# A change to a kernel

A Trainium2 kernel in raw Bass. Each change is traced through the code before it is run; then its result is given, and at the end why.

## The inputs

From the reference program:

~~~python
kernel_name = 'mk_gnn_resnorm_d2_gnn_r8_7746ac'
_drawn_inputs = setup_inputs
def setup_inputs(seed: int=0):
    np.random.seed(seed)
    _w = jnp.asarray
    def _rec_inputs():
        import jax
        import jax.numpy as jnp
        _gk = jax.random.key(seed)
        x = -0.0002117 + 1 * jax.random.normal(jax.random.fold_in(_gk, 1), (12500, 256), jnp.float32)
        src = jax.random.randint(jax.random.fold_in(_gk, 2), (200000,), 0, 12500, jnp.int32)
        dst = jax.random.randint(jax.random.fold_in(_gk, 3), (200000,), 0, 12500, jnp.int32)
        _o = jnp.argsort(dst, stable=True)
        src = src[_o]
        dst = dst[_o]
        return (x, src, dst)
    x, src, dst = _rec_inputs()
    def _L0_gnn_setup():
        import jax, jax.numpy as jnp
        import numpy as np
        N, D_DIM, K, R = (12500, 256, 4, 16)
        E_RAND = 200000
        ETA, LAM, C = (0.5, 0.1, 0.5)
        key = jax.random.key(seed)
        k1, k2, k3, k4 = jax.random.split(key, 4)
        Z = jax.random.normal(k1, (N, D_DIM), jnp.float32)
        U = jax.random.normal(k2, (K, D_DIM, R), jnp.float32) / np.float32(np.sqrt(D_DIM))
        Dmat = jax.random.normal(k3, (D_DIM, D_DIM), jnp.float32) / np.float32(np.sqrt(D_DIM))
        head_w = jnp.ones((K,), jnp.float32) / K
        rnd = jax.random.randint(k4, (2, E_RAND), 0, N)
        loops = jnp.stack([jnp.arange(N), jnp.arange(N)])
        edge_index = jnp.concatenate([rnd, loops], axis=1)
        return {'Z': Z, 'U': U, 'Dmat': Dmat, 'head_w': head_w, 'edge_index': edge_index}
    _L0_gnn_all = _L0_gnn_setup()
    _L0_gnn_in = {k: v for k, v in _L0_gnn_all.items() if k in ('U', 'Dmat', 'head_w')}
    del _L0_gnn_all
    def _L1_gnn_setup():
        import jax, jax.numpy as jnp
        import numpy as np
        N, IN_CH, HEADS, OUT_CH, E = (6250, 256, 4, 64, 100000)
        key = jax.random.key(seed)
        k1, k2, k3, k4, k5 = jax.random.split(key, 5)
        x = jax.random.normal(k1, (N, IN_CH), dtype=jnp.float32)
        edge_index = jax.random.randint(k2, (2, E), 0, N, dtype=jnp.int64)
        bw = float(np.sqrt(6.0 / (IN_CH + HEADS * OUT_CH)))
        ba = float(np.sqrt(6.0 / (HEADS + OUT_CH)))
        weight = jax.random.uniform(k3, (IN_CH, HEADS * OUT_CH), jnp.float32, -bw, bw)
        attn_l = jax.random.uniform(k4, (HEADS, OUT_CH), jnp.float32, -ba, ba)
        attn_r = jax.random.uniform(k5, (HEADS, OUT_CH), jnp.float32, -ba, ba)
        return {'x': x, 'edge_index': edge_index, 'weight': weight, 'attn_l': attn_l, 'attn_r': attn_r}
    _L1_gnn_all = _L1_gnn_setup()
    _L1_gnn_in = {k: v for k, v in _L1_gnn_all.items() if k in ('weight', 'attn_l', 'attn_r')}
    del _L1_gnn_all
    return {'x': x, 'src': src, 'dst': dst, 'L0_gnn_U': _L0_gnn_in['U'], 'L0_gnn_Dmat': _L0_gnn_in['Dmat'], 'L0_gnn_head_w': _L0_gnn_in['head_w'], 'L1_gnn_weight': _L1_gnn_in['weight'], 'L1_gnn_attn_l': _L1_gnn_in['attn_l'], 'L1_gnn_attn_r': _L1_gnn_in['attn_r']}
def setup_inputs(seed=0):
    import zlib
    import numpy as np
    out = dict(_drawn_inputs(seed))
    spreads = {'L0_gnn_head_w': (0.25, 0.6)}
    factors = {'L0_gnn_U': 2.913}
    for name, (base, spread) in spreads.items():
        noise = np.random.default_rng([zlib.crc32(name.encode()), seed]).standard_normal(out[name].shape)
        drawn = base * np.exp(spread * noise) if base else spread * noise
        out[name] = jnp.asarray(drawn.astype(out[name].dtype))
    for name, factor in factors.items():
        out[name] = (out[name] * factor).astype(out[name].dtype)
    return out
~~~

## The kernel

This version passes the check below. Parts that the changes do not touch are left out, as marked.

~~~python
from contextlib import ExitStack
import numpy as np
import concourse.bass as bass
from concourse import mybir
from concourse.alu_op_type import AluOpType as ALU
F32 = mybir.dt.float32
I32 = mybir.dt.int32
BF16 = mybir.dt.bfloat16
ACT = mybir.ActivationFunctionType
AX_X = mybir.AxisListType.X
P = 128
N = 12500
E = 200000
D = 256
DC = D // P
K, R = 4, 16
KR = K * R
H, O = 4, 64
HO = H * O
NT = -(-N // P)
ET = -(-E // P)
LASTN = N - (NT - 1) * P
B = 32
S = -(-(ET + NT) // P) * P
SG = S // P
NB = S // B
REAL = ET + NT - 1
G = 8
NG = B // G
RING = 4 * G
EG = -(-ET // G)
# ... lines 32 to 38 stand in the diff
NEG = -1e30
PAD = P * (NT + 2)
ETA, LAM, EPS = 0.5, 0.1, 1e-5
T7 = 7
NG7 = NT // T7
# ... lines 44 to 47 left out
YB = 4
ROOM = NT * D + 64
# ... lines 50 to 55 left out
SCAN_PARTS = tuple((c, min(c + CH, AW)) for c in range(0, AW, CH))
assert NT % YT == 0 and NY == NB - 3 and G == 2 * Q
assert NG7 // 2 == 7 and NT % (2 * T7) == 0 and S % (2 * B) == 0 and ET + NT <= S and E % P in (0, 64)
def spread(ap, axis, n):
    shape = list(ap.shape)
# ... lines 61 to 67 stand in the diff
    def loop(self, i, per):
        self.base, self.n, self.i, self.per = self.base + self.n, 0, i, per
# ... lines 70 to 75 left out
def program(nc, x, xT, src_rows, dst_rows, u, dmat, head_w, weight, attn_l, attn_r, out):
    ctx = ExitStack()
    with ctx:
        def sb(name, shape, dt=F32):
            return ctx.enter_context(nc.sbuf_tensor(name, shape, dt))
        def sem(name):
            return ctx.enter_context(nc.semaphore(name))
        reset_rows = nc.dram_tensor("reset_rows", (S, P), F32).ap()
        z_table = nc.dram_tensor("z_table", (NT * P, KR), F32).ap()
        xmz_table = nc.dram_tensor("xmz_table", (NT * P, D), F32).ap()
        x1_table = nc.dram_tensor("x1_table", (NT * P, D), F32).ap()
        arena = sb("arena", [P, ROOM])
        at = [0]
        def part(width):
            a = arena[:, at[0]:at[0] + width]
# ... lines 91 to 103 stand in the diff
        ulast = oflat[:, S:2 * S]
        keeprow = ulast[0:1, :]
# ... lines 106 to 111 left out
        srcf = srcf_flat.rearrange("p (g e) -> p g e", e=P)
        ulo = diag[:, 0:S // 2].bitcast(BF16).rearrange("p (g n) -> p g n", n=P)
# ... lines 114 to 120 stand in the diff
        walk = xto_flat[:, S:2 * S].rearrange("p (g n) -> p g n", n=P)
        walk_i = xto_flat[:, S:2 * S].bitcast(I32)
        walk_j = xto_flat[:, 2 * S:2 * S + NB * NG].bitcast(I32)
# ... lines 124 to 131 stand in the diff
        arow = tspace[32:33, :]
        irow = tspace[64:65, :]
# ... lines 134 to 136 left out
        didx = sb("didx", [P, 2, B])
# ... lines 138 to 154 left out
        x1T = sb("x1T", [P, 2, D])
        x1T_row = x1T[0:1, :, :].rearrange("a r d -> a (r d)")
        needs = x1T[64:65, :, :].rearrange("a r d -> a (r d)")[:, 0:2 * NB * NG].bitcast(I32)
# ... lines 158 to 170 left out
        ident_b = sb("ident_b", [P, P], BF16)
        iota_b = sb("iota_b", [P, P], BF16)
# ... lines 173 to 179 stand in the diff
            assert xat[0] <= 2 * T7 * D
            return a
        prod = xpart(G * KR).rearrange("p (j c) -> p j c", j=G)
        fwd0, fwd, rev0, rev, xexp, eexp = [xpart(P) for _ in range(6)]
# ... lines 184 to 190 stand in the diff
        assert yat + S // 2 <= 2 * T7 * D
        dspace = sb("dspace", [P, 2, YT, D])
# ... lines 193 to 200 left out
        mz = sb("mz", [P, DC, D])
        w3 = sb("w3", [KR, D])
        wtmp = gs
        agn = sb("agn", [P, 2, T7, KR])
        agn_flat = agn[:, :, :, :].rearrange("p h t c -> p (h t c)")
        shift, corner = agn_flat[:, YT * D:YT * D + P], agn_flat[:, YT * D + P:YT * D + 2 * P]
        logits = agn_flat[:, YT * D:YT * D + 2 * P].rearrange("p (h q) -> p h q", h=2)
        xq = [a.rearrange("p t d -> p (t d)").rearrange("p (c n) -> p c n", c=DC) for a in (xin[:, 0], xin[:, 1], xTb[:, 0], xTb[:, 1])]
        xmz = agn[:, :, :, :].rearrange("p h t c -> p (h t c)")[:, 0:YT * D]
        rec = agn[:, :, :, :].rearrange("p h t c -> p (h t c)")[:, 0:NT * K].rearrange("p (t k) -> p t k", k=K)
        lastcol = sb("lastcol", [P, SG + 1])
        aT = [sslot[0:KR, 0:T7 * P].bitcast(F32), tspace[0:KR, 0:T7 * P].bitcast(F32)]
# ... lines 213 to 219 left out
        xmz_buf = [xto[:, 0, :, 0:D], xto[:, 1, :, 0:D], xin[:, 0], xin[:, 1], xTb[:, 0], xTb[:, 1]]
        psum = [ctx.enter_context(nc.psum_tensor(f"bank{i}", [P, 512], F32)) for i in range(8)]
        sum_ps = psum[0:2]
        same_row = psum[0][:, Q * AW:Q * AW + CH * (B + 1)]
        same = same_row.rearrange("p (c j) -> p c j", c=CH)
        tr_ps = [p[:, :].bitcast(BF16) for p in psum[2:4]]
        zd_ps = psum[4:6]
        mid_ps, row_ps = psum[6], psum[7]
        gT_bank = [psum[0], psum[1], psum[6], psum[7]]
# ... lines 229 to 235 stand in the diff
        iotas, consts, ones_set = sem("iotas"), sem("consts"), sem("ones_set")
        v_step = sem("v_step")
# ... lines 238 to 243 left out
        zf_ps, zf_copied = sem("zf_ps"), sem("zf_copied")
        prep_ps, prep_read, prep_exp = sem("prep_ps"), sem("prep_read"), sem("prep_exp")
        idx_ready = sem("idx_ready")
        gathered = [[sem(f"gathered{h}{g}") for g in range(NG)] for h in range(2)]
# ... lines 248 to 250 left out
        ends_ready, ends_row = sem("ends_ready"), sem("ends_row")
        carry_ready, carry_col = sem("carry_ready"), sem("carry_col")
# ... lines 253 to 260 stand in the diff
        last_stored = [sem(f"last_stored{i}") for i in range(3)]
        resets_in = [sem(f"resets_in{h}") for h in range(2)]
# ... lines 263 to 265 left out
        x2_in = [sem(f"x2_in{i}") for i in range(NG7)]
# ... lines 267 to 279 left out
        def rows_of(table, t, n):
            return table[bass.ds(t * P, n * P), :].rearrange("(t p) c -> p t c", p=P)
# ... lines 282 to 287 left out
        def _(sp):
# ... lines 289 to 296 left out
            for g in range(NG7):
# ... lines 298 to 306 left out
                sp.wait_ge(zf_copied, g + 1)
                sp.dma_start(rows_of(z_table, g * T7, T7), zf[:, g * T7:(g + 1) * T7, :]).then_inc(z_out[g // T7], 16)
# ... lines 309 to 311 left out
            def copy_steps(b, h, g, uses):
                start = type(b) is int and b < 2
                if not start:
                    sp.wait_ge(sums_ps, (B // Q) * (b - 2) + (B // Q // NG) * (g + 1))
# ... lines 316 to 345 left out
            def load_tiles(n, h):
                sp.dma_start(xe[:, h, :, :], xT[:, :, bass.ds(n * YT * P, YT * P)].rearrange("c p n -> p c n")).then_inc(xe_in[h], 16)
            def turn(b, h, uses, store, load):
# ... lines 349 to 357 left out
                for g in range(2, NG):
                    copy_steps(b, h, g, uses)
            for g in range(2, NG):
# ... lines 361 to 363 left out
            for g in range(NG):
                copy_steps(1, 1, g, 1)
            with nc.sync.Fori(1, NB // 2 - 2) as i:
                for h in range(2):
                    turn(2 * i + h, h, i + 1, True, True)
            for b in range(NB - 4, NB):
                turn(b, b % 2, b // 2 + 1, b - 2 < NY, b - 1 < NY)
            def load_rows(g):
                if g == NG7 - 1:
# ... lines 373 to 375 left out
                    sp.dma_start(x1[:, g * T7:(g + 1) * T7, :], rows_of(x, g * T7, T7)).then_inc(x2_in[g], 16)
            def load_xmz(g):
# ... lines 378 to 396 stand in the diff
            sp.wait_ge(last_stored[2], B // 2)
            for g in range(4, XB):
                load_xmz(g)
            for g in range(NG7):
                if g + XB < NG7:
# ... lines 402 to 414 left out
        def _(pool):
# ... lines 416 to 418 left out
            for g in range(SG):
                pool.indirect_dma_start(dst_step[:, g, :], None, dst_rows,
                                        bass.IndirectOffsetOnAxis(ap=istep_i[:, g:g + 1], axis=0)).then_inc(dst_gathered, 16)
            nc.gpsimd.iota(arow, [[0, S // NSPARE], [1, NSPARE]], base=NT + 1, channel_multiplier=0).then_inc(iotas, 1)
            pool.wait_ge(idx_ready, 1)
            for i in range(2):
                pool.wait_ge(z_out[i], 16 * T7)
            for q in range(EG):
# ... lines 427 to 430 left out
                if q >= 4:
                    pool.wait_ge(copied, pool.value_load(frees[0:1, q - 4:q - 3], min_val=1, max_val=NB * NG))
                    nc.gpsimd.nop(nofuse=True)
                for e in range(q * G, min((q + 1) * G, ET)):
                    pool.indirect_dma_start(ring[:, e % RING, :], None, z_table,
                                            bass.IndirectOffsetOnAxis(ap=sslot[:, e:e + 1], axis=0)).then_inc(tiles_in[q % 2], 16)
# ... lines 437 to 439 left out
            for g in range(NG):
                _, tiles = nc.values_load_multi_w_load_instructions(
# ... lines 442 to 449 left out
            for g in range(NG):
                _, tiles = nc.values_load_multi_w_load_instructions(
# ... lines 452 to 456 left out
                for u in range(g * G, (g + 1) * G):
                    if stored_by(u) == 1:
                        if u >= NSPARE:
                            pool.wait_ge(last_stored[1], u // NSPARE)
                        nc.gpsimd.tensor_copy(acc[:, bass.ds(tiles[u % G], 1), :].rearrange("p a c -> p (a c)"), state[:, :, 1 + u]
                                              ).then_inc(last_stored[1], 1)
            for g in range(NG7):
                pool.wait_ge(rec_ready, 1 if g < 2 else 2)
                a = acc[:, g * T7:(g + 1) * T7, 0:KR].rearrange("p t (k r) -> p t k r", r=R)
                nc.gpsimd.tensor_tensor(a, a, spread(rec[:, g * T7:(g + 1) * T7, :].rearrange("p t (k a) -> p t k a", a=1), 3, R),
                                        ALU.mult).then_inc(agn_ready, 1)
            pool.wait_ge(table_out, 16 * NG7)
            for n in range(NT):
# ... lines 470 to 472 left out
                pool.indirect_dma_start(xin[:, h, t, :], None, x1_table,
                                        bass.IndirectOffsetOnAxis(ap=src1[:, n:n + 1], axis=0)).then_inc(rows_in[h][t], 16)
                pool.indirect_dma_start(xTb[:, h, t, :], None, x1_table,
                                        bass.IndirectOffsetOnAxis(ap=dst1[:, n:n + 1], axis=0)).then_inc(rows_in[h][t], 16)
        @block.vector
        def _(dve):
# ... lines 479 to 482 left out
            V.memset(spare_col[:, 0:1], 1.0)
            V.memset(ones[:, :], 1.0).then_inc(v_step, 1)
# ... lines 485 to 491 stand in the diff
            V.tensor_copy(iota_b[:, :], iota_i[:, :])
            V.tensor_copy(iota_row[:, :], iota_i[:, :]).then_inc(v_step, 1)
# ... lines 494 to 498 left out
            V.tensor_scalar(pno[:, 2:3], stepno[:, 0:1], float(P - 1), None, ALU.subtract).then_inc(v_step, 1)
            dve.wait_ge(v_step, vn.next())
            V.tensor_scalar(ident[:, :], iota_row[:, :], pno[:, 0:1], None, ALU.is_equal)
            V.tensor_scalar(ident_b[:, :], iota_row[:, :], pno[:, 0:1], None, ALU.is_equal)
            V.tensor_scalar(shift[:, :], iota_row[:, :], pno[:, 1:2], None, ALU.is_equal)
            V.tensor_scalar(corner[:, :], iota_row[:, :], pno[:, 2:3], None, ALU.is_equal)
# ... lines 505 to 516 left out
            V.tensor_tensor(uhi, spread(istep[:, :].rearrange("p (g a) -> p g a", a=1), 2, SG),
                            spread(iota_row[:, 0:SG].rearrange("p (a n) -> p a n", a=1), 1, SG), ALU.is_equal)
            for g in range(SG):
                last = V.tensor_scalar(ulo[:, g, :], iota_b[:, :], lastt[:, g:g + 1], None, ALU.is_equal)
# ... lines 521 to 526 left out
            V.tensor_tensor(istep[:, :], istep[:, :], psum[5][:, P:P + SG], ALU.subtract).then_inc(v_step, 1)
# ... lines 528 to 531 left out
            V.tensor_tensor(tstep[:, :], stepno[:, :], istep[:, :], ALU.subtract).then_inc(v_step, 1)
# ... lines 533 to 537 left out
            def table_out_of_psum(table, p0, p1):
                for g in range(0, SG, 4):
# ... lines 540 to 554 stand in the diff
            V.tensor_copy(walk[:, :, 64:96], spread(istep[:, :].rearrange("p (g a) -> p g a", a=1), 2, 32))
            V.tensor_copy(walk[:, :, 96:P], spread(lastt_i[:, :].rearrange("p (g a) -> p g a", a=1), 2, 32)).then_inc(rows_made, 1)
# ... lines 557 to 598 left out
            V.tensor_tensor(cont[:, :, 1:P], dloc[:, :, 1:P], dloc[:, :, 0:P - 1], ALU.is_equal)
            V.tensor_tensor(cont[:, :, 0], dloc[:, :, 0], plast[:, :], ALU.is_equal).then_inc(v_step, 1)
            dve.wait_ge(v_step, vn.next())
# ... lines 602 to 609 stand in the diff
            V.memset(keeprow[0:1, 0:1], 0.0)
            V.tensor_tensor(keeprow[0:1, 1:S], trow[0:1, 1:S], trow[0:1, 0:S - 1], ALU.is_equal).then_inc(keeprow_ready, 1)
# ... lines 612 to 618 left out
            V.tensor_tensor(other, other, here, ALU.subtract).then_inc(v_step, 1)
            dve.wait_ge(v_step, vn.next())
            V.tensor_tensor(other, other, stays[:, :, 1:B], ALU.mult).then_inc(v_step, 1)
            dve.wait_ge(v_step, vn.next())
# ... lines 623 to 635 stand in the diff
            dve.wait_ge(weights_in, 16 * 5)
            V.tensor_reduce(hsum[0:1, 0:1], hw[0:1, 0, :], AX_X, ALU.max).then_inc(v_step, 1)
            dve.wait_ge(v_step, vn.next())
            V.tensor_scalar(hw[0:1, 1, :], hw[0:1, 0, :], hsum[0:1, 0:1], None, ALU.subtract).then_inc(prep_read, 1)
# ... lines 640 to 650 left out
            V.tensor_tensor(mz[:, :, :].rearrange("p c d -> p (c d)"), dm[:, :, :].rearrange("p c d -> p (c d)"), psum[6][:, :], ALU.subtract).then_inc(v_step, 1)
# ... lines 652 to 668 left out
            V.tensor_copy(w3[:, :], psum[4][0:KR, 0:D]).then_inc(prep_read, 1)
# ... lines 670 to 677 left out
            def copy_indices(b, h):
                V.tensor_copy(didx[:, h, :], dslot[:, bass.ds(b * B, B)]).then_inc(v_step, 1)
                dve.wait_ge(v_step, vn.next())
            def make_onehot(b, h, g, reused):
# ... lines 682 to 688 stand in the diff
                here = G if not (type(b) is int and b == NB - 1) else min(G, REAL - b * B - g * G)
                dve.wait_ge(gathered[h][g], 16 * (G * (uses - 1) + here))
                V.tensor_tensor(prod[:, :, :], zs[:, h, g * G:(g + 1) * G, 0:KR],
                                zd_ps[g % 2][:, :].rearrange("p (j c) -> p j c", j=G), ALU.mult).then_inc(zd_used, 1)
                dve.wait_ge(zd_used, NG * b + g + 1)
                last = V.tensor_reduce(logits[:, h, g * G * K:(g + 1) * G * K], prod[:, :, :].rearrange("p j (k r) -> p (j k) r", r=R),
                                       AX_X, ALU.add)
                if g == NG - 1:
# ... lines 697 to 702 left out
            def begin_scan(b):
                dve.wait_ge(keep_ready, b + 1)
                for c0, c1, r in ((0, KR, R), (KR, AW, 1)):
# ... lines 706 to 710 left out
                dve.wait_ge(sums_copied, (b + 1) * (B // Q))
            def scan_parts(to, parts):
                for c0, c1 in parts:
                    part_done = V.tensor_tensor_scan(to[:, c0:c1, :].rearrange("p c j -> p (c j)"), same_row[:, 0:(c1 - c0) * (B + 1)],
# ... lines 715 to 726 left out
            def period(b, h, uses, reused=True, more=True):
                first = type(b) is int and b == 0
# ... lines 729 to 779 left out
                V.tensor_tensor(ratio[0:1, 0, :], ratio[0:1, 0, :], back[0:1, 0:K], ALU.subtract)
# ... lines 781 to 785 left out
                V.tensor_tensor(xexp, mid_ps[:, 0:P], rev, ALU.subtract).then_inc(x_ready, 1)
                if not first and more:
                    scan_steps(b - 1, type(b) is int and b == 1)
                dve.wait_ge(et_ready, b + 1)
                V.tensor_copy(zs[:, h, :, KR:AW], mid_ps[:, 0:P].rearrange("p (j k) -> p j k", k=K)).then_inc(weights_read, 1)
                dve.wait_ge(weights_read, b + 1)
                def weigh(g):
# ... lines 793 to 820 stand in the diff
            copy_indices(0, 0)
            for g in range(NG):
# ... lines 823 to 825 left out
            with nc.vector.Fori(1, NB // 2 - 1) as i:
# ... lines 827 to 829 left out
                vn.end(NB // 2 - 2)
            period(NB - 2, 0, NB // 2)
            period(NB - 1, 1, NB // 2, more=False)
            begin_scan(NB - 1)
            dve.wait_ge(state_stored, B * (NB - 2))
            scan_parts(state, SCAN_PARTS).then_inc(scan_done, 1)
            b, n = NB - 1, 0
            for g in range(NG):
                _, tiles = nc.values_load_multi_w_load_instructions(
# ... lines 839 to 843 left out
                for u in range(g * G, (g + 1) * G):
                    if stored_by(u) == 2:
                        if n >= 2:
                            dve.wait_ge(last_stored[2], n - 1)
                        V.tensor_copy(acc[:, bass.ds(tiles[u % G], 1), :].rearrange("p a c -> p (a c)"), state[:, :, 1 + u]
# ... lines 849 to 854 left out
            for t0, t1 in ((0, 2 * T7), (2 * T7, NT)):
                V.tensor_scalar(rec[:, t0:t1, :], acc[:, t0:t1, KR:AW], 1e-16, None, ALU.add).then_inc(v_step, 1)
# ... lines 857 to 872 left out
            for k in range(NT + 6):
                if k < NT:
                    g, t = k // T7, k % T7
                    if t == 0:
                        dve.wait_ge(x2_in[g], 16 if g < NG7 - 1 else 32)
                        dve.wait_ge(xmz_in[g % XB], 16 * (g // XB + 1))
                    dve.wait_ge(y_ps, k + 1)
                    if t not in ADDED_BY_PE:
                        b = xmz_buf[g % XB][:, t, :]
                        V.tensor_tensor(b, psum[2 + k % YB][:, 0:D], b, ALU.add).then_inc(y_summed, 1)
# ... lines 883 to 909 left out
            def attend_group(g, n0, n1):
# ... lines 911 to 918 left out
                V.tensor_tensor(z, z, spread(lmax[:, 0:m, 0:1], 2, H), ALU.subtract).then_inc(lg_ready, 1)
# ... lines 920 to 928 left out
                for t0 in range(0, m, 2):
                    ts = slice(t0, min(t0 + 2, m))
# ... lines 931 to 936 left out
                for t0 in range(0, m, 2):
                    ts = slice(t0, min(t0 + 2, m))
# ... lines 939 to 954 left out
            dve.wait_ge(table_out, 16 * NG7)
# ... lines 956 to 960 left out
        def _(pe):
            T = nc.tensor
            def steps_of(b, g):
                _, tiles = nc.values_load_multi_w_load_instructions(
# ... lines 965 to 967 left out
            def project_group(g):
                pe.wait_ge(x_in[g % 4], 16 * (g // 4 + 1))
                if g >= 4:
                    pe.wait_ge(zf_copied, g - 3)
# ... lines 972 to 979 left out
            def count_ends():
# ... lines 981 to 987 left out
                T.matmul(psum[5][:, P:P + SG], ones_b[:, :], ends_b[:, :], start=True, stop=True).then_inc(count_ps, 1)
# ... lines 989 to 1016 left out
            T.matmul(psum[7][:, 0:SG], corner[:, :], lastcol[:, 0:SG], start=False, stop=True).then_inc(plast_ready, 1)
# ... lines 1018 to 1020 left out
            for g in range(10, NG7):
                project_group(g)
            pe.wait_ge(keeprow_ready, 1)
            for n in range(0, S, 512):
                m = min(512, S - n)
                T.matmul(psum[4 + n // 512][:, 0:m], ones[0:1, :], keeprow[0:1, n:n + m], start=True, stop=True).then_inc(bcast_ready, 1)
            pe.wait_ge(tab_read, 7)
            T.transpose(psum[4][:, 0:P], okrow[:, 0, :], ident[:, :]).then_inc(tab_ps, 1)
            pe.wait_ge(weights_in, 16 * 5)
            pe.wait_ge(tab_read, 8)
            T.matmul(psum[7][:, :], ones[0:1, :], attn[0:1, :], start=True, stop=True)
            for a in range(DC):
                for c in range(DC):
                    T.matmul(psum[4][:, a * D:(a + 1) * D], dm[:, c, a * P:(a + 1) * P], dm[:, c, :], start=(c == 0), stop=(c == DC - 1))
            pe.wait_ge(prep_read, 2)
            T.matmul(psum[5][:, 0:K], ones[0:1, :], hw[0:1, 1, :], start=True, stop=True).then_inc(prep_ps, 1)
            pe.wait_ge(prep_read, 3)
            for a in range(DC):
                for c in range(DC):
                    last = T.matmul(psum[6][:, a * D:(a + 1) * D], gs[:, c, a * P:(a + 1) * P], dm[:, c, :], start=(c == 0), stop=(c == DC - 1))
            last.then_inc(prep_ps, 1)
            pe.wait_ge(prep_read, 5)
            for c in range(DC):
                last = T.matmul(psum[4][0:KR, 0:D], wur[:, c, :, :].rearrange("p k r -> p (k r)"), mz[:, c, :], start=(c == 0), stop=(c == DC - 1))
            last.then_inc(prep_ps, 1)
            pe.wait_ge(prep_read, 6)
            def transpose_onehots(b, h, g):
                if g >= 2 or not (type(b) is int and b == 0):
# ... lines 1049 to 1055 stand in the diff
                if g >= 2 or not (type(b) is int and b == 0):
# ... lines 1057 to 1078 stand in the diff
                    if more:
                        transpose_onehots(b + 1, 1 - h, g)
                def multiply_x(t):
                    for c in range(DC):
                        last = T.matmul(zd_ps[1][:, t * D:(t + 1) * D], xe[:, 1 - h, c, t * P:(t + 1) * P], mz[:, c, :],
# ... lines 1084 to 1087 left out
                T.transpose(mid_ps[:, 0:P], logits[:, h, :], ident[:, :]).then_inc(lt_ready, 1)
                pe.wait_ge(ends_ready, b + 1)
                T.matmul(row_ps[0:1, 0:P], fwd0[:, P - 1:P], ident[:, :], start=True, stop=True)
                T.matmul(row_ps[0:1, P:2 * P], inmin[:, :], ident[:, :], start=True, stop=True)
                T.matmul(row_ps[0:1, 2 * P:3 * P], resets[:, h, 0:1], ident[:, :], start=True, stop=True).then_inc(ends_row, 1)
                next_transposes(0)
                pe.wait_ge(carry_ready, b + 1)
                T.matmul(row_ps[:, 384:385], carry[0:1, 0:P], ones[0:1, 0:1], start=True, stop=True).then_inc(carry_col, 1)
                next_transposes(1)
                pe.wait_ge(heads_ready, b + 1)
                T.matmul(row_ps[0:1, 0:P], rev0[:, 0:1], ident[:, :], start=True, stop=True).then_inc(heads_row, 1)
                next_transposes(2)
                pe.wait_ge(back_ready, b + 1)
                T.matmul(row_ps[:, 385:386], backx[0:1, :], ones[0:1, 0:1], start=True, stop=True).then_inc(back_col, 1)
# ... lines 1102 to 1106 left out
                T.transpose(mid_ps[:, 0:P], eexp, ident[:, :]).then_inc(et_ready, 1)
                pe.wait_ge(ratio_ready, b + 1)
                T.matmul(row_ps[:, 386:386 + K], ones[0:1, :], ratio[0:1, 1, :], start=True, stop=True).then_inc(scale_ready, 1)
# ... lines 1110 to 1120 left out
                if more:
                    expand(b + 1, 3)
# ... lines 1123 to 1129 stand in the diff
            period(1, 1, 1)
            with nc.tensor.Fori(1, NB // 2 - 1) as i:
                for h in range(2):
                    period(2 * i + h, h, i + h)
            period(NB - 2, 0, dense=False)
            period(NB - 1, 1, more=False, dense=False)
            def transpose_sums(g):
# ... lines 1137 to 1139 left out
                T.nop(nofuse=True)
                for t in range(T7):
                    last = T.transpose(psum[t // 4][0:KR, (t % 4) * P:(t % 4 + 1) * P], acc[:, g * T7 + t, 0:KR], ident[:, :])
                    if t in (3, T7 - 1):
                        last.then_inc(aT_ps, 1)
            pe.wait_ge(scan_done, NB)
# ... lines 1146 to 1150 left out
            for n in range(NT):
# ... lines 1152 to 1160 left out
                last = T.matmul(psum[2 + n % YB][:, 0:D], aT[g % 2][:, t * P:(t + 1) * P], w3[:, :], start=True, stop=not by_pe)
                if by_pe:
                    if t == ADDED_BY_PE[0]:
                        pe.wait_ge(xmz_in[g % XB], 16 * (g // XB + 1))
                    last = T.matmul(psum[2 + n % YB][:, 0:D], ident[:, :], xmz_buf[g % XB][:, t, :], start=False, stop=True)
                last.then_inc(y_ps, 1)
                if t == (1 if g == 0 else 0) and g < NG7 - 1:
                    transpose_sums(g + 1)
            def transpose_rows(n):
# ... lines 1170 to 1173 left out
                for a, rows_of_tile in enumerate((xin, xTb)):
                    for c in range(DC):
                        last = T.transpose(gT_bank[n % GB][:, (a * DC + c) * P:(a * DC + c + 1) * P], rows_of_tile[:, h, t, c * P:(c + 1) * P], ident[:, :])
                last.then_inc(gT_ps, 1)
            def project_rows(n):
# ... lines 1179 to 1181 left out
                to = psum[2 + n % YB]
                for c in range(DC):
                    T.matmul(to[:, 0:XW], gT[:, n % GB, (DC + c) * P:(DC + c + 1) * P], wx[:, c, 0:XW], start=(c == 0), stop=False)
                for c in range(DC):
                    last = T.matmul(to[:, HO:XW], gT[:, n % GB, c * P:(c + 1) * P], wx[:, c, XW:WW], start=False, stop=(c == DC - 1))
# ... lines 1187 to 1193 left out
        def _(act):
            A = nc.scalar
# ... lines 1196 to 1218 stand in the diff
                _, tiles = nc.values_load_multi_w_load_instructions(
                    arow[0:1, bass.ds(b * B + g * G, G)], engines=[mybir.EngineType.Activation], min_val=0, max_val=NT + NSPARE,
# ... lines 1221 to 1225 left out
                for u in range(g * G, (g + 1) * G):
                    if u >= NSPARE:
                        act.wait_ge(state_stored, B * b + u - NSPARE + 1)
                    A.activation(acc[:, bass.ds(tiles[u % G], 1), :].rearrange("p a c -> p (a c)"), state[:, :, 1 + u], ACT.Copy
                                 ).then_inc(state_stored, 1)
            def copy_onehots(b, h, g):
                if not (type(b) is int and b == 0):
                    act.wait_ge(zd_ready, NG * (b - 1) + g + 1)
                act.wait_ge(oneT_ps, NG * b + g + 1)
                if g == 0:
                    A.activation(first_col[:, h:h + 1], tr_ps[0][:, 0:1], ACT.Copy)
                A.activation(onehotT[:, g * G:(g + 1) * G, :].rearrange("p j e -> p (j e)"), tr_ps[g % 2][:, :], ACT.Copy).then_inc(oneT_ready, 1)
            def copy_keeps(b):
                A.activation(same[:, :, 1:B + 1], spread(keep[:, bass.ds(b * B, B)].rearrange("p (a j) -> p a j", a=1), 1, CH),
                             ACT.Copy).then_inc(keep_ready, 1)
            def copy_sums(b, first):
                if not first:
                    act.wait_ge(scan_done, b)
                for q in range(B // Q):
                    act.wait_ge(sums_ps, (B // Q) * b + q + 1)
                    A.activation(sums[:, :, 1 + q * Q:1 + (q + 1) * Q].rearrange("p c j -> p j c"),
                                 sum_ps[q % 2][:, 0:Q * AW].rearrange("p (j c) -> p j c", c=AW), ACT.Copy).then_inc(sums_copied, 1)
                    if q == B // Q - 2:
                        copy_keeps(b)
            def period(b, h, more=True, dense=True):
                first = type(b) is int and b == 0
# ... lines 1252 to 1263 left out
                A.activation(eexp, xexp, ACT.Exp, scale=float(R) ** -0.5).then_inc(e_ready, 1)
                A.activation(ratio[0:1, 1, :], ratio[0:1, 0, :], ACT.Exp, scale=float(R) ** -0.5).then_inc(ratio_ready, 1)
                if more:
                    copy_onehots(b + 1, 1 - h, 3)
                if dense:
# ... lines 1269 to 1271 left out
                    A.activation(xmz, zd_ps[1][:, :], ACT.Copy, bias=-ETA * LAM).then_inc(xmz_copied, 1)
# ... lines 1273 to 1287 left out
            for g in range(NG):
                _, tiles = nc.values_load_multi_w_load_instructions(
# ... lines 1290 to 1301 left out
            def root(g, h, m, variance, ready):
                act.wait_ge(variance, g + 1)
                A.activation(rstd[:, h, 0:m, 0], rstd[:, h, 0:m, 2], ACT.Sqrt).then_inc(ready, 1)
            def copy_sums_T(g):
                if g >= 2:
                    act.wait_ge(y_ps, (g - 1) * T7)
                for q in range(2):
                    act.wait_ge(aT_ps, 2 * g + q + 1)
                    n = 4 if q == 0 else T7 - 4
                    A.activation(aT[g % 2][:, q * 4 * P:(q * 4 + n) * P], psum[q][0:KR, 0:n * P], ACT.Copy).then_inc(aT_ready, 1)
# ... lines 1312 to 1322 left out
            def copy_rows_T(n):
# ... lines 1324 to 1326 left out
                A.activation(gT[:, n % GB, :], gT_bank[n % GB][:, :], ACT.Copy).then_inc(gT_ready, 1)
            def copy_xt(n, g, n0):
# ... lines 1329 to 1331 left out
                A.activation(xto[:, g % 2, n - n0, 0:XW], psum[2 + n % YB][:, 0:XW], ACT.Copy).then_inc(xt1_copied, 1)
            def exp_logits(g, n0, n1):
                act.wait_ge(lg_ready, g + 1)
                z = lg[:, g % 2, 0:n1 - n0, :]
                A.activation(z, z, ACT.Exp).then_inc(lg_exp, 1)
# ... lines 1337 to 1381 left out
~~~

## The check

Each version is built for the chip and then run in the instruction-level simulator with its race detector on. The run must end, and the outputs must be finite and agree with the reference within bounds. A version can fail by a data race, a semaphore race, a deadlock, NaN or inf, wrong values, a read of memory that it has not written, or a refusal by the build. The simulator fills memory that was never written with NaN and refuses most reads of bytes that still belong to an earlier tile. The race detector takes semaphore waits and drains, with what follows from them, as order. Queue order serves between TensorE's matmuls and transposes, except in the row-tile case below; on another engine it does not order a compute instruction's write after an earlier compute instruction's read, whatever the distance. It also counts as data races, when nothing orders them, two engines on one PSUM bank and 32-partition quadrant, reads included; two matmuls from different row tiles of one tiling mode into one bank and quadrant; and two Pool instructions in which different Q7 cores both read or both write the same 16 partitions, the cores being counted from each operand's start partition. A wait on an engine's compute instruction covers its earlier compute instructions. Most reads of SBUF or PSUM bytes last written under another tensor's name are refused, padding included.

## Change 1, to the kernel above

~~~diff
--- before.py
+++ after.py
@@ -32,7 +32,6 @@
 LAST_EG = ET - (EG - 1) * G
 Q = 4
 NSPARE = 4
-ZP = 3
 AW = KR + K
 XW = HO + H
 WW = XW + H
@@ -61,7 +60,7 @@
     shape[axis] = n
     return ap.broadcast_to(shape)
 def top(ap):
-    return ap.bitcast(BF16).rearrange("p j (c two) -> p j c two", two=2)[:, :, :, 1]
+    return ap.bitcast(BF16).rearrange("p (c two) -> p c two", two=2)[:, :, 1]
 class Count:
     def __init__(self):
         self.base, self.n, self.i, self.per = 0, 0, None, 0
@@ -91,13 +90,14 @@
             at[0] += width
             assert at[0] <= ROOM
             return a
-        z3 = part((NT + 1) * ZP * KR // 2).bitcast(BF16).rearrange("p (t s c) -> p t s c", s=ZP, c=KR)
+        zf = part((NT + 1) * KR).rearrange("p (t c) -> p t c", c=KR)
         zs = part(2 * B * AW).rearrange("p (h j c) -> p h j c", h=2, j=B)
         ring = part(RING * KR).rearrange("p (r c) -> p r c", c=KR)
         dslot = part(S // 2).bitcast(BF16)
         oflat = arena[:, at[0]:at[0] + 4 * S]
-        onehot = part(B * P).bitcast(BF16).rearrange("p (h j n) -> p h j n", h=2, j=B)
-        onehotT = part(B * P // 2).bitcast(BF16).rearrange("p (j e) -> p j e", j=B)
+        onehot0 = part(B * P)
+        tail_at = at[0]
+        onehotT = part(B * P).rearrange("p (j e) -> p j e", j=B)
         sums = part(AW * (B + 1)).rearrange("p (c j) -> p c j", c=AW)
         x1 = arena[:, 0:NT * D].rearrange("p (t d) -> p t d", d=D)
         diag = oflat[:, 0:S]
@@ -114,7 +114,6 @@
         uhi = diag[:, S // 2:S // 2 + SG * SG // 2 + 1].bitcast(BF16)[:, 0:SG * SG].rearrange("p (g n) -> p g n", n=SG)
         acc = sb("acc", [P, NT + 1 + NSPARE, AW])
         gT = acc[:, :, :].rearrange("p t c -> p (t c)")[:, 0:GB * 512].rearrange("p (r d) -> p r d", r=GB)
-        zf = acc[:, :, :].rearrange("p t c -> p (t c)")[:, 0:NT * KR].rearrange("p (t c) -> p t c", c=KR)
         xto = sb("xto", [P, 2, T7, WW])
         xto_flat = xto[:, :, :, :].rearrange("p h t c -> p (h t c)")
         dst_sb = xto_flat[:, 0:S].bitcast(I32).rearrange("p (g e) -> p g e", e=P)
@@ -124,8 +123,6 @@
         zs_flat = zs.rearrange("p h j c -> p (h j c)")
         dst_step = zs_flat[:, 0:S].bitcast(I32).rearrange("p (g e) -> p g e", e=P)
         src_all = zs_flat[:, S:2 * S].bitcast(I32).rearrange("p (g e) -> p g e", e=P)
-        rest = xto_flat[:, 0:B * AW].rearrange("p (j c) -> p j c", c=AW)
-        low = xto_flat[:, B * AW:B * AW + B * AW // 2].bitcast(BF16).rearrange("p (j c) -> p j c", c=AW)
         sslot = sb("sslot", [P, S], I32)
         tspace = sb("tspace", [P, S], I32)
         trow = tspace[0:1, :]
@@ -173,7 +170,12 @@
         xin = sb("xin", [P, 2, T7, D])
         xTb = sb("xTb", [P, 2, T7, D])
         xin_flat = xin[:, :, :, :].rearrange("p h t d -> p (h t d)")
-        xat = [AW * (B + 1)]
+        onehot1 = (xto_flat[:, 0:(B - G) * P], xin_flat[:, 0:G * P])
+        xat = [G * P]
+        def hot(h, j):
+            if h == 0:
+                return onehot0[:, j * P:(j + 1) * P]
+            return onehot1[0][:, j * P:(j + 1) * P] if j < B - G else onehot1[1][:, (j - B + G) * P:(j - B + G + 1) * P]
         def xpart(width):
             a = xin_flat[:, xat[0]:xat[0] + width]
             xat[0] += width
@@ -184,7 +186,7 @@
         xTb_flat = xTb[:, :, :, :].rearrange("p h t d -> p (h t d)")
         state = xTb_flat[:, 0:AW * (B + 1)].rearrange("p (c j) -> p c j", c=AW)
         yat = AW * (B + 1)
-        state_a = arena[:, 4 * T7 * D:4 * T7 * D + AW * (B + 1)].rearrange("p (c j) -> p c j", c=AW)
+        state_a = arena[:, tail_at:tail_at + AW * (B + 1)].rearrange("p (c j) -> p c j", c=AW)
         resets = xTb_flat[:, yat:yat + 2 * (P + 1)].rearrange("p (h e) -> p h e", h=2)
         yat += 2 * (P + 1)
         keep = xTb_flat[:, yat:yat + S // 2].bitcast(BF16)
@@ -229,7 +231,6 @@
         edges_in, u_in, weights_in = sem("edges_in"), sem("u_in"), sem("weights_in")
         src_in, resets_out = sem("src_in"), sem("resets_out")
         x_in = [sem(f"x_in{i}") for i in range(len(xq))]
-        z_rest = sem("z_rest")
         weights_read = sem("weights_read")
         stats_ready = sem("stats_ready")
         z_out = [sem(f"z_out{i}") for i in range(2)]
@@ -253,8 +254,7 @@
         heads_ready, heads_row = sem("heads_ready"), sem("heads_row")
         back_ready, back_col = sem("back_ready"), sem("back_col")
         x_ready, e_ready, ratio_ready, et_ready = sem("x_ready"), sem("e_ready"), sem("ratio_ready"), sem("et_ready")
-        z_parts, scale_ready = sem("z_parts"), sem("scale_ready")
-        weighted, rest_ready, parts_ready = sem("weighted"), sem("rest_ready"), sem("parts_ready")
+        scale_ready, weighted = sem("scale_ready"), sem("weighted")
         sums_ps, sums_copied, keep_ready, scan_done, state_stored = (
             sem("sums_ps"), sem("sums_copied"), sem("keep_ready"), sem("scan_done"), sem("state_stored"))
         keeprow_ready = sem("keeprow_ready")
@@ -378,19 +378,20 @@
                 sp.dma_start(xmz_buf[g % XB], rows_of(xmz_table, g * T7, T7)).then_inc(xmz_in[g % XB], 16)
             sp.wait_ge(zd_ready, NG * NB)
             sp.wait_ge(logits_ready, NB)
-            for g in range(4):
+            sp.wait_ge(sums_ps, (B // Q) * (NB - 1))
+            for g in (0, 1, 2, 6, 7, 8):
                 load_rows(g)
             sp.wait_ge(xmz_out, 16 * NY)
             sp.wait_ge(sums_ps, (B // Q) * NB)
             for g in range(2):
                 load_xmz(g)
-            for g in range(6, 8):
+            for g in range(3, 6):
                 load_rows(g)
             sp.wait_ge(scan_done, NB)
             for g in range(2, 4):
                 load_xmz(g)
             sp.wait_ge(state_stored, B * (NB - 1))
-            for g in (4, 5, *range(8, NG7)):
+            for g in range(9, NG7):
                 load_rows(g)
             sp.wait_ge(last_stored[0], B // NSPARE)
             sp.wait_ge(last_stored[1], B // NSPARE)
@@ -485,7 +486,7 @@
             vn.next()
             V.memset(rnext[0:1, P - K:P], 0.0)
             V.memset(backx[0:1, P - K:P], NEG)
-            V.memset(z3[:, NT, :, :], 0.0)
+            V.memset(zf[:, NT, :], 0.0)
             V.memset(carry[0:1, P:P + K], NEG).then_inc(v_step, 1)
             vn.next()
             dve.wait_ge(iotas, 2)
@@ -540,15 +541,6 @@
                     m = min(4, SG - g) * P
                     last = V.tensor_copy(table[p0:p1, g * P:g * P + m], psum[4 + g // 4][p0:p1, 0:m])
                 last.then_inc(tab_read, 1)
-            def z_remainder(s, half):
-                dve.wait_ge(z_parts, 2 * half + s + 1)
-                if s == 0:
-                    dve.wait_ge(z_out[half], 16 * T7)
-                for t in range(half * NT // 2, (half + 1) * NT // 2, T7):
-                    part = slice(t, t + T7)
-                    to = zf[:, part, :] if s == 0 else z3[:, part, ZP - 1, :]
-                    last = V.tensor_tensor(to, zf[:, part, :], z3[:, part, s, :], ALU.subtract)
-                last.then_inc(z_rest, 1)
             dve.wait_ge(src_in, 16)
             V.tensor_copy(srcf[:, :, :], src_all[:, :, :]).then_inc(srcf_ready, 1)
             V.tensor_copy(walk[:, :, 0:64], spread(tstep[:, :].rearrange("p (g a) -> p g a", a=1), 2, 64))
@@ -602,8 +594,6 @@
             V.tensor_tensor(cont[:, :, :], cont[:, :, :], okrow[:, :, :], ALU.mult).then_inc(v_step, 1)
             dve.wait_ge(v_step, vn.next())
             V.tensor_scalar(cont[:, :, :], cont[:, :, :], 1.0, -NEG, ALU.subtract, ALU.mult).then_inc(reset_ready, 1)
-            z_remainder(0, 0)
-            z_remainder(1, 0)
             dve.wait_ge(tab_ps, 3)
             table_out_of_psum(dslot, 0, P)
             dve.wait_ge(tab_read, 4)
@@ -623,13 +613,11 @@
             V.tensor_tensor(here, here, other, ALU.add).then_inc(v_step, 1)
             dve.wait_ge(v_step, vn.next())
             V.tensor_copy(arow, arowf).then_inc(tab_read, 1)
-            z_remainder(0, 1)
             for n in range(0, S, 512):
                 m = min(512, S - n)
                 dve.wait_ge(bcast_ready, 1 + n // 512)
                 last = V.tensor_copy(keep[:, n:n + m], psum[4 + n // 512][:, 0:m])
             last.then_inc(tab_read, 1)
-            z_remainder(1, 1)
             V.tensor_copy(okrow[:, 0, :], dst_sb[:, 0, :]).then_inc(tab_read, 1)
             dve.wait_ge(tab_ps, 4)
             V.tensor_copy(dst1[:, :], psum[4][:, 0:P]).then_inc(tab_read, 1)
@@ -682,7 +670,7 @@
                 if reused and g == 0:
                     dve.wait_ge(sums_ps, (b - 1) * (B // Q))
                 for j in range(g * G, (g + 1) * G):
-                    last = V.tensor_scalar(onehot[:, h, j, :], iota_b[:, :], didx[:, h, j:j + 1], None, ALU.is_equal)
+                    last = V.tensor_scalar(hot(h, j), iota_b[:, :], didx[:, h, j:j + 1], None, ALU.is_equal)
                 last.then_inc(onehot_ready, 1)
             def head_products(b, h, g, uses):
                 dve.wait_ge(zd_ready, NG * b + g + 1)
@@ -793,28 +781,8 @@
                     z = zs[:, h, g * G:(g + 1) * G, 0:KR].rearrange("p j (k r) -> p j k r", r=R)
                     w = spread(mid_ps[:, g * G * K:(g + 1) * G * K].rearrange("p (j k a) -> p j k a", k=K, a=1), 3, R)
                     V.tensor_tensor(z, z, w, ALU.mult).then_inc(weighted, 1)
-                def leave_rest(g):
-                    js = slice(g * G, (g + 1) * G)
-                    dve.wait_ge(weighted, NG * b + g + 1)
-                    V.tensor_tensor(rest[:, js, :], zs[:, h, js, :], top(zs[:, h, js, :]), ALU.subtract).then_inc(rest_ready, 1)
-                def leave_low(g):
-                    js = slice(g * G, (g + 1) * G)
-                    dve.wait_ge(rest_ready, NG * b + g + 1)
-                    V.tensor_tensor(low[:, js, :], rest[:, js, :], top(rest[:, js, :]), ALU.subtract).then_inc(parts_ready, 1)
-                weigh(0)
-                weigh(1)
-                if not first:
-                    dve.wait_ge(sums_ps, (B // Q) * b)
-                leave_rest(0)
-                weigh(2)
-                leave_rest(1)
-                leave_low(0)
-                weigh(3)
-                leave_rest(2)
-                leave_low(1)
-                leave_rest(3)
-                leave_low(2)
-                leave_low(3)
+                for g in range(NG):
+                    weigh(g)
                 dve.wait_ge(scale_ready, b + 1)
                 V.tensor_scalar(fac[:, :], row_ps[:, 386:386 + K], 1.0, first_col[:, h:h + 1], ALU.subtract, ALU.mult).then_inc(v_step, 1)
                 dve.wait_ge(v_step, vn.next())
@@ -1049,7 +1017,7 @@
                     pe.wait_ge(oneT_ready, NG * b + g - 1)
                 pe.wait_ge(onehot_ready, NG * b + g + 1)
                 for u in range(G):
-                    last = T.transpose(tr_ps[g % 2][:, u * P:(u + 1) * P], onehot[:, h, g * G + u, :], ident_b[:, :])
+                    last = T.transpose(tr_ps[g % 2][:, u * P:(u + 1) * P], top(hot(h, g * G + u)), ident_b[:, :])
                 last.then_inc(oneT_ps, 1)
             def expand(b, g):
                 tiles = steps_of(b, g)
@@ -1057,22 +1025,17 @@
                     pe.wait_ge(zd_used, NG * b + g - 1)
                 pe.wait_ge(oneT_ready, NG * b + g + 1)
                 for u in range(G):
-                    for s in range(ZP):
-                        last = T.matmul(zd_ps[g % 2][:, u * KR:(u + 1) * KR], onehotT[:, g * G + u, :],
-                                        z3[:, bass.ds(tiles[u], 1), s, :].rearrange("p a c -> p (a c)"), start=(s == 0), stop=(s == ZP - 1))
+                    last = T.matmul(zd_ps[g % 2][:, u * KR:(u + 1) * KR], onehotT[:, g * G + u, :],
+                                    zf[:, bass.ds(tiles[u], 1), :].rearrange("p a c -> p (a c)"), start=True, stop=True)
                 last.then_inc(zd_ready, 1)
             def add_up(b, h, q0, q1):
                 for q in range(q0, q1):
                     if q >= 2 or not (type(b) is int and b == 0):
                         pe.wait_ge(sums_copied, (B // Q) * b + q - 1)
                     if q % 2 == 0:
-                        pe.wait_ge(parts_ready, NG * b + q // 2 + 1)
-                    js = slice(q * Q, (q + 1) * Q)
-                    parts = (top(zs[:, h, js, :]), top(rest[:, js, :]), low[:, js, :])
+                        pe.wait_ge(weighted, NG * b + q // 2 + 1)
                     for u in range(q * Q, (q + 1) * Q):
-                        for s in range(ZP):
-                            last = T.matmul(sum_ps[q % 2][:, (u % Q) * AW:(u % Q + 1) * AW], onehot[:, h, u, :], parts[s][:, u % Q, :],
-                                            start=(s == 0), stop=(s == ZP - 1))
+                        last = T.matmul(sum_ps[q % 2][:, (u % Q) * AW:(u % Q + 1) * AW], hot(h, u), zs[:, h, u, :], start=True, stop=True)
                     last.then_inc(sums_ps, 1)
             def period(b, h, xe_uses=None, more=True, dense=True):
                 def next_transposes(g):
@@ -1123,7 +1086,7 @@
                 add_up(b, h, 4, 8)
             for g in range(NG):
                 transpose_onehots(0, 0, g)
-            pe.wait_ge(z_rest, 4)
+            pe.wait_ge(zf_copied, NG7)
             for g in range(NG):
                 expand(0, g)
             period(0, 0, dense=False)
@@ -1196,23 +1159,8 @@
             def copy_z(g):
                 act.wait_ge(zf_ps, g + 1)
                 A.activation(zf[:, g * T7:(g + 1) * T7, :].rearrange("p t c -> p (t c)"), psum[g % 4][:, 0:T7 * KR], ACT.Copy).then_inc(zf_copied, 1)
-            def z_part(s, half):
-                ts = slice(half * NT // 2, (half + 1) * NT // 2)
-                if s == 1:
-                    act.wait_ge(z_rest, 2 * half + 1)
-                else:
-                    act.wait_ge(zf_copied, (half + 1) * T7)
-                A.activation(z3[:, ts, s, :], zf[:, ts, :], ACT.Copy).then_inc(z_parts, 1)
-            for g in range(8):
+            for g in range(NG7):
                 copy_z(g)
-            z_part(0, 0)
-            for g in range(8, 11):
-                copy_z(g)
-            z_part(1, 0)
-            for g in range(11, NG7):
-                copy_z(g)
-            z_part(0, 1)
-            z_part(1, 1)
             act.wait_ge(prep_read, 1)
             A.activation(hw[0:1, 2, :], hw[0:1, 1, :], ACT.Exp).then_inc(prep_exp, 1)
             def store_states(b, g):
~~~

### Trace

1. The diff, in order.
 - `ZP` goes and `top` becomes 2-D.
 - Arena: `z3` (bf16 parts) becomes fp32 `zf`; `onehot` becomes `onehot0`; `onehotT` becomes fp32; `tail_at` is new.
 - `zf` leaves `acc`; `rest` and `low` leave `xto_flat`.
 - `onehot1` is laid over `xto_flat` and `xin_flat`; `xat` starts at G*P; `hot(h, j)` is new.
 - `state_a` moves to `tail_at`.
 - `z_rest`, `z_parts`, `rest_ready`, `parts_ready` go; `weighted` stays.
 - SP's final `load_rows` order changes.
 - DVE loses `z_remainder` and the rest/low stages.
 - PE transposes `top(hot(..))`, does one fp32 matmul in `expand` and in `add_up`, and waits on `zf_copied`.
 - ACT loses `z_part`.

2. Space in the arena. NT=98, ET=1563, S=1664, NB=52, NG=4, AW=68. ROOM=98*256+64=25152 columns. `zf` 0..6336, `zs` ..10688, `ring` ..12736, `dslot` ..13568, `onehot0` ..17664 (= `tail_at`), `onehotT` ..21760, `sums` ..24004. `oflat` is 13568..20224. All fit, and `arena` itself does not grow.
 `onehot1` takes xto 0..3072 of 3696 and xin 0..1024. `hot(1, 23)` ends at 3072 and `hot(1, 24)` starts at xin 0. `walk_j` starts at 3328, clear of it.

3. Operand legality. `hot` is fp32 [P, 128]. Bitcast to bf16 it is [P, 256], and `top` takes every second element, the high half. For 1.0 and 0.0 that half is exactly 1.0 and 0.0. The transpose then has bf16 data, `ident_b` and a bf16 PSUM output, as required. A step of 2 elements is an ordinary step along dim 1. `expand` multiplies fp32 `onehotT` by fp32 `zf`; `add_up` multiplies fp32 `hot` by fp32 `zs`. No matmul mixes widths. Each output slice is written once with `start=True`; the Trainium skill's PSUM page says `first_mm` clears bits and not data, so neighbouring slices in the bank keep their sums.

4. Who writes `zf`, and is it complete before `expand`? ACT runs `copy_z(g)` for 14 groups, each incrementing `zf_copied`; PE waits `zf_copied, NG7` = 14. Tile NT is set by `V.memset(zf[:, NT, :], 0.0)` at DVE's start, long before the `prep_read` and `onehot_ready` values that PE waits on. Closed.

5. Waits that leave with `z_remainder`. Could PE's first transposes into `tr_ps` (banks 2, 3) meet ACT still reading groups 10 and 11 there? `pe.wait_ge(z_rest, 4)` came after those transposes, so the old order ran through DVE's `z_parts` waits and `tab_read`. Now ACT's queue has `A.activation(hw[0:1, 2, :], ...ACT.Exp).then_inc(prep_exp, 1)` after all 14 copies. The normalised `hw[0:1, 1, :]` that PE multiplies after `prep_read, 2` needs that exp, though the `prep_exp` wait is among omitted lines. PE passes `prep_read, 6` before the transposes, and a wait covers earlier instructions. Banks 0 and 1 (groups 12, 13) follow the same way. This closes as far as the printed lines go.

6. ACT no longer waits on DVE between copies. `project_group` still waits `zf_copied, g - 3` before reusing one of four banks, so no cycle arises. `z_table` is read out of `zf` by SP after `zf_copied, g + 1`; Pool waits both `z_out` semaphores before gathering, and SP's ring copies depend on those gathers, so a later overwrite of `zf` is ordered after the store.

7. `onehot0` and `onehot1` reuse. `make_onehot(b)` waits `sums_ps >= 8*(b-1)`, so block b-2, the last user of that half, is summed. For b=3 this is 16, blocks 0 and 1. The first fill of `onehot1` is b=1, over `dst_sb` and `walk`. The last printed read of `dst_sb` is DVE's `okrow[:, 0, :]` copy, followed by semaphore waits; `walk` goes through PE transposes that DVE has consumed. In xin, `xq` was read by `project_group`; DVE waited `bcast_ready`, which PE increments after groups 10..13. The xin range 0..2244 was reserved by the old `xat`, and in the old layout no printed line uses it beyond `xq` and the late buffers. An unseen view there cannot be ruled out.

8. `onehotT` now reaches `oflat` offsets 4096..8192 instead of 4096..6144, so offsets 6144..6656 meet ACT earlier. That is the tail of the setup rows in `oflat`, whose front was already overwritten by `onehotT` at the same moment. Whole-row setup operations finish together, so the same waits serve.

9. `weighted` replaces `parts_ready`. `weigh(g)` increments to NG*b+g+1. PE for q=0,2,4,6 waits NG*b+1..4; with G=2Q, group q//2 holds exactly steps q*4..q*4+7. For b=51, q=6, the value is 208, which DVE's 52*4 increments reach. The weight columns KR:AW were written before `weigh(0)` in DVE's queue, and the wait covers them. Does PE now reach bank 0 while DVE still scans `same_row` there? `scan_steps(b - 1, ..)` stands ahead of `weigh` on DVE, so `weighted` covers it. `mid_ps` is not overwritten until the next period, after PE waits for all four weights.

10. Removed `dve.wait_ge(sums_ps, (B // Q) * b)` guarded only `rest` and `low`, now gone; `make_onehot` has its own wait. `zs` refill by SP waits `sums_ps` 8*(b-2)+2*(g+1), the two sums of group g. Closed.

11. `state_a` at 17664..19908 lies in `onehotT`. DVE's final write to `state` waits `state_stored, B * (NB - 2)`, so `state_a` serves block 50. That scan needs `sums_copied` 8*51, hence PE's `add_up(50, 0, 4, 8)`. In PE's period, `expand(b + 1, 3)` precedes that add_up, so `onehotT` has its last reader behind it, and ACT's last write lies behind that expand. Ordered.

12. Final loads, 1792 columns each.
 - Early groups: 0..2 cover 0..5376, all `zf` (last `zd_ready` 208 waited).
 - Group 6 is 10752..12544, ring; its copies are covered by `logits_ready, NB`, since DVE waited every `gathered`.
 - Groups 7 and 8 cover 12544..16128: ring tail, `dslot` (copied into `didx` long before) and `onehot0`. `onehot0` last serves block 50, and SP now waits `sums_ps, (B // Q) * (NB - 1)` = 408.
 - Groups 3..5 cover 5376..10752, `zs`, after `sums_ps` 416.
 - Groups 9..13 start at 16128, touching `state_a` and `sums`, after `scan_done, NB` and `state_stored, B * (NB - 1)`.
 The list holds all 14 groups once.
 `load_xmz(0)` and `(1)` overwrite `onehot1` in xto after `sums_ps` 416; xin buffers come after `scan_done`.

13. Values: fp32 matmuls replace three-part bf16 sums, so accuracy does not fall. `acc` no longer holds `zf`; it is filled by the state stores, each over whole [P, AW] columns, and its printed readers use only those.

14. No fault was found. The riskiest new accesses are `state_a` over `onehotT`, closed by `expand(b + 1, 3)` preceding the sums, and the early load over `onehot0`, closed by `sp.wait_ge(sums_ps, (B // Q) * (NB - 1))`. What remains is unseen use of xin 0..2244 or of `walk_i`. The forecast is a pass.

Verdict before the run: it passes the check (chance of passing: 80 in 100).

### Result

The version read memory that it had not written, or went out of bounds.

~~~text
RuntimeError: Attempt to read data for sbuf tensor arena (id: 6) accessed memory that's partially uninitialized
~~~

## Why change 1 failed

Another version passed the same check. Against the failing version:

~~~diff
--- before.py
+++ after.py
@@ -94,10 +94,11 @@
         zs = part(2 * B * AW).rearrange("p (h j c) -> p h j c", h=2, j=B)
         ring = part(RING * KR).rearrange("p (r c) -> p r c", c=KR)
         dslot = part(S // 2).bitcast(BF16)
+        at[0] = NT * D + 4 - AW * (B + 1) - 2 * B * P
         oflat = arena[:, at[0]:at[0] + 4 * S]
         onehot0 = part(B * P)
-        tail_at = at[0]
         onehotT = part(B * P).rearrange("p (j e) -> p j e", j=B)
+        spare_at = at[0] - AW * (B + 1)
         sums = part(AW * (B + 1)).rearrange("p (c j) -> p c j", c=AW)
         x1 = arena[:, 0:NT * D].rearrange("p (t d) -> p t d", d=D)
         diag = oflat[:, 0:S]
@@ -186,7 +187,7 @@
         xTb_flat = xTb[:, :, :, :].rearrange("p h t d -> p (h t d)")
         state = xTb_flat[:, 0:AW * (B + 1)].rearrange("p (c j) -> p c j", c=AW)
         yat = AW * (B + 1)
-        state_a = arena[:, tail_at:tail_at + AW * (B + 1)].rearrange("p (c j) -> p c j", c=AW)
+        state_a = arena[:, spare_at:spare_at + AW * (B + 1)].rearrange("p (c j) -> p c j", c=AW)
         resets = xTb_flat[:, yat:yat + 2 * (P + 1)].rearrange("p (h e) -> p h e", h=2)
         yat += 2 * (P + 1)
         keep = xTb_flat[:, yat:yat + S // 2].bitcast(BF16)
@@ -379,7 +380,7 @@
             sp.wait_ge(zd_ready, NG * NB)
             sp.wait_ge(logits_ready, NB)
             sp.wait_ge(sums_ps, (B // Q) * (NB - 1))
-            for g in (0, 1, 2, 6, 7, 8):
+            for g in (0, 1, 2, *range(6, 11)):
                 load_rows(g)
             sp.wait_ge(xmz_out, 16 * NY)
             sp.wait_ge(sums_ps, (B // Q) * NB)
@@ -391,7 +392,7 @@
             for g in range(2, 4):
                 load_xmz(g)
             sp.wait_ge(state_stored, B * (NB - 1))
-            for g in range(9, NG7):
+            for g in range(11, NG7):
                 load_rows(g)
             sp.wait_ge(last_stored[0], B // NSPARE)
             sp.wait_ge(last_stored[1], B // NSPARE)
~~~

The layout after the change stops short of the last node tile. `x1 = arena[:, 0:NT * D]` ends at column 25088, but `sums` now ends at 6336+4352+2048+832+4096+4096+2244 = 24004. Tile 97 of `x1` is columns 24832..25088. `LASTN` is 12500-97*128 = 84, so `x` has no data for partitions 84..127 of that tile. The last group's load is split in two, as `16 if g < NG7 - 1 else 32` shows.

In the kernel before the change, `sums` covered 22880..25124, so those bytes already held finite old sums. Now nothing printed writes them. A later full-partition operation on `x1`, likely in the residual and normalisation loop (not printed), meets "partially uninitialized" bytes of `arena`. The rule is the simulator's, given by the check and the message.

The repair's `at[0] = NT * D + 4 - AW * (B + 1) - 2 * B * P` is 14656. It puts `sums` at 22848..25092, over the whole tail. `state_a` and the load order change too, but they do not supply the missing bytes. The padding rows still hold stale sums, so the repair supplies finite bytes rather than real data.

Harm on a chip is unclear: a Vector operation keeps partitions apart, as the Trainium skill's VectorE page says, but the lines deciding whether padding rows are stored or gathered are not printed.

The trace in hindsight. Step 2 found that `sums` ends at 24004 and closed with "All fit, and `arena` itself does not grow." It assumed that fitting under `ROOM` was enough and never set 24004 against the view `x1 = arena[:, 0:NT * D]`, which ends at 25088.

Step 12 missed it again. "Groups 9..13 start at 16128, touching `state_a` and `sums`" asks only whether earlier users are finished. Group 13 is 23296..25088 and runs 1084 columns past `sums`. The step also counted every group as fully loaded, although `LASTN` gives 84 rows and `if g == NG7 - 1:` with the wait of 32 marks the last group as special.

Comparing the old end of `sums`, 25124, with the new one would have shown that partitions 84..127 of tile 97 lost their only earlier writer. Step 12 also labels 5376..10752 as `zs`; that range includes the tail of `zf` and the first 64 columns of `ring`, which its waits cover as well. Step 14's pass therefore weighed these columns by overwrite order alone, and its list of what remained open, `xin` 0..2244 and `walk_i`, left them out.

To carry over. When a change shrinks or moves parts of a shared arena, compare the end of the written parts with every view that spans them, and check padding rows that a partial last load leaves to an earlier tenant's bytes.
